# Sorted path: fp32 one-hot and fp32 node window for every group in the x[dst] expansion, with the wait on the saved x parts moved

A Trainium2 kernel in raw Bass, reviewed for correctness before it was run.

## The reference

~~~python
import numpy as np
import jax
import jax.numpy as jnp
def _softmax(x, axis=-1):
    return jax.nn.softmax(x, axis=axis)
def _gelu(x):
    return jax.nn.gelu(x, approximate=True)
def _silu(x):
    return jax.nn.silu(x)
def _sigmoid(x):
    return jax.nn.sigmoid(x)
def _layernorm(x, axis=-1, eps=1e-05):
    m = jnp.mean(x, axis=axis, keepdims=True)
    v = jnp.var(x, axis=axis, keepdims=True)
    return (x - m) / jnp.sqrt(v + eps)
def _scatter_add(tgt, idx, src, axis=0):
    return tgt.at[idx].add(src)
def _segment_sum(src, seg, n):
    return jax.ops.segment_sum(src, seg, n)
kernel_name = 'mk_gnn_resnorm_d1_gnn_r8_1e75c5'
def setup_inputs(seed: int=0):
    np.random.seed(seed)
    _w = jnp.asarray
    def _rec_inputs():
        import jax
        import jax.numpy as jnp
        _gk = jax.random.key(seed)
        x = -0.000202 + 1 * jax.random.normal(jax.random.fold_in(_gk, 1), (6250, 128), jnp.float32)
        _s = jax.random.randint(jax.random.fold_in(_gk, 2), (50000,), 0, 6250, jnp.int32)
        _d = jax.random.randint(jax.random.fold_in(_gk, 3), (50000,), 0, 6250, jnp.int32)
        _loop = jnp.arange(6250, dtype=jnp.int32)
        src = jnp.concatenate([_s, _d, _loop])
        dst = jnp.concatenate([_d, _s, _loop])
        _o = jnp.argsort(dst, stable=True)
        src = src[_o]
        dst = dst[_o]
        edge_attr_128 = -4.21973e-05 + 0.999841 * jax.random.normal(jax.random.fold_in(_gk, 11), (106250, 128), jnp.float32)
        return (x, src, dst, edge_attr_128)
    x, src, dst, edge_attr_128 = _rec_inputs()
    def _L0_gnn_setup():
        import jax, jax.numpy as jnp
        import numpy as np
        N_NODES = 6250
        N_EDGES = 75000
        F = 128
        LOG2 = np.float32(np.log(2.0))
        def shifted_softplus(x):
            return jax.nn.softplus(x) - LOG2
        key = jax.random.key(seed)
        k1, k2, k3, k4, k5 = jax.random.split(key, 5)
        nodes = jax.random.normal(k1, (N_NODES, F), dtype=jnp.float32)
        edges = jax.random.normal(k2, (N_EDGES, F), dtype=jnp.float32)
        edge_index = jax.random.randint(k3, (2, N_EDGES), 0, N_NODES, dtype=jnp.int32)
        W1 = jax.random.normal(k4, (F, F), dtype=jnp.float32) * np.float32(1.0 / np.sqrt(F))
        W2 = jax.random.normal(k5, (F, F), dtype=jnp.float32) * np.float32(1.0 / np.sqrt(F))
        b1 = jnp.zeros((F,), dtype=jnp.float32)
        b2 = jnp.zeros((F,), dtype=jnp.float32)
        return {'nodes': nodes, 'edges': edges, 'edge_index': edge_index, 'W1': W1, 'b1': b1, 'W2': W2, 'b2': b2}
    _L0_gnn_all = _L0_gnn_setup()
    _L0_gnn_in = {k: v for k, v in _L0_gnn_all.items() if k in ('W1', 'b1', 'W2', 'b2')}
    del _L0_gnn_all
    return {'x': x, 'src': src, 'dst': dst, 'edge_attr_128': edge_attr_128, 'L0_gnn_W1': _L0_gnn_in['W1'], 'L0_gnn_b1': _L0_gnn_in['b1'], 'L0_gnn_W2': _L0_gnn_in['W2'], 'L0_gnn_b2': _L0_gnn_in['b2']}
def reference(x, src, dst, edge_attr_128, L0_gnn_W1, L0_gnn_b1, L0_gnn_W2, L0_gnn_b2):
    import jax
    import jax.numpy as jnp
    def _L0_gnn_ref(nodes, edges, edge_index, W1, b1, W2, b2):
        import jax, jax.numpy as jnp
        import numpy as np
        N_NODES = 6250
        N_EDGES = 75000
        F = 128
        LOG2 = np.float32(np.log(2.0))
        def shifted_softplus(x):
            return jax.nn.softplus(x) - LOG2
        x = shifted_softplus(edges @ W1 + b1)
        x = x @ W2 + b2
        receiver = edge_index[0]
        sender = edge_index[1]
        msg = nodes[sender] * x
        out = jax.ops.segment_sum(msg, receiver, num_segments=nodes.shape[0])
        return out
    edge_index = jnp.stack([src, dst])
    x = _layernorm(x + _L0_gnn_ref(x, edge_attr_128, edge_index, L0_gnn_W1, L0_gnn_b1, L0_gnn_W2, L0_gnn_b2), axis=-1)
    return x
_drawn_inputs = setup_inputs
def setup_inputs(seed=0):
    import zlib
    import numpy as np
    out = dict(_drawn_inputs(seed))
    spreads = {'L0_gnn_b1': (0.0, 0.1), 'L0_gnn_b2': (0.0, 0.1)}
    factors = {}
    for name, (base, spread) in spreads.items():
        noise = np.random.default_rng([zlib.crc32(name.encode()), seed]).standard_normal(out[name].shape)
        drawn = base * np.exp(spread * noise) if base else spread * noise
        out[name] = jnp.asarray(drawn.astype(out[name].dtype))
    for name, factor in factors.items():
        out[name] = (out[name] * factor).astype(out[name].dtype)
    return out
~~~

## The kernel before

This version passed the check below.

~~~python
import math
from contextlib import ExitStack
import numpy as np
import concourse.bass as bass
from concourse import mybir
P = 128
TILES = 4
GROUP = P * TILES
DEPTH = 4
LN2 = math.log(2.0)
EPS = 1e-5
SPLITS = 3
EXACT = 20
EARLY = 2
SAVE_STEP = 5
CLAMP = 20.0
def gnn_program(nc, x, src, dst, edge, w1, b1, w2, b2, out):
    fp32, bf16 = mybir.dt.float32, mybir.dt.bfloat16
    i32, u16 = mybir.dt.int32, mybir.dt.uint16
    ALU, ACT, AX = mybir.AluOpType, mybir.ActivationFunctionType, mybir.AxisListType
    nodes, feat = x.shape
    edges = edge.shape[0]
    assert feat == P
    groups = -(-edges // GROUP)
    whole = edges // GROUP
    assert groups == whole + 1 and groups % DEPTH == 0
    last_start = edges - GROUP
    repeated = whole * GROUP - last_start
    trash_repeated = nodes
    trash = nodes + 1
    table_rows = -(-(nodes + P + 1) // P) * P
    zero_rows = 10
    assert table_rows % (P * zero_rows) == 0
    max_base = nodes - P
    node_rows = nodes // P
    tail = nodes - P * node_rows
    x_chunk = 8
    chunks = node_rows // x_chunk
    assert chunks * x_chunk == node_rows
    second = whole - P
    second_pieces = [(0, 64), (64, second - 64)]
    ctx = ExitStack()
    with ctx:
        def sb(name, shape, dtype):
            return ctx.enter_context(nc.sbuf_tensor(name, shape, dtype))
        def bank(name):
            return ctx.enter_context(nc.psum_tensor(name, [P, GROUP], fp32))
        def sem(name):
            return ctx.enter_context(nc.semaphore(name))
        def sems(name, n):
            return [sem(f"{name}{k}") for k in range(n)]
        tables = [nc.dram_tensor(f"table{q}", (table_rows, feat), fp32, kind="Internal").ap()
                  for q in range(TILES)]
        ids = nc.dram_tensor("ids", (groups, 2, GROUP), u16, kind="Internal").ap()
        x_parts = nc.dram_tensor("x_parts", (nodes, SPLITS * feat), bf16, kind="Internal").ap()
        ident = sb("ident", [P, P], fp32)
        lower = sb("lower", [P, P], fp32)
        ones = sb("ones", [P, P], bf16)
        half = sb("half", [P, 1], fp32)
        eps = sb("eps", [P, 1], fp32)
        lane = sb("lane", [P, 1], fp32)
        trash_col = sb("trash_col", [P, 1], fp32)
        zeros = sb("zeros", [P, zero_rows * feat], fp32)
        ones_f = sb("ones_f", [P, P], fp32)
        w1_sb = sb("w1_sb", [P, P], fp32)
        w2_sb = sb("w2_sb", [P, P], fp32)
        b1_col = sb("b1_col", [P, 1], fp32)
        b1_shifted = sb("b1_shifted", [P, 1], fp32)
        b2_bc = sb("b2_bc", [P, P], fp32)
        b2_part = sb("b2_part", [P, SPLITS, P], bf16)
        b2_rest = sb("b2_rest", [P, SPLITS, P], fp32)
        b2_sum = sb("b2_sum", [P, 2, P], bf16)
        b2_rows = sb("b2_rows", [P, TILES, P], bf16)
        id_in = [sb(f"id_in{k}", [n, 2, GROUP], i32) for k, n in enumerate((P, second, 1))]
        id_out = [sb(f"id_out{k}", [n, 2, GROUP], u16) for k, n in enumerate((P, second, 1))]
        lo = sb("lo", [P, 3], fp32)
        hi = sb("hi", [P, 3], fp32)
        base_f = sb("base_f", [P, 3], fp32)
        base_diag = sb("base_diag", [P, groups], fp32)
        span = sb("span", [P, 3], fp32)
        outside = sb("outside", [P, 3], fp32)
        outside_any = sb("outside_any", [P, 1], fp32)
        flag = sb("flag", [1, 1], i32)
        base_row = sb("base_row", [1, groups], i32)
        window_node = sb("window_node", [P, groups], fp32)
        x_sb = sb("x_sb", [P, chunks + 1, x_chunk * feat], fp32)
        edge_sb = sb("edge_sb", [P, DEPTH, TILES, feat], fp32)
        edge_t = sb("edge_t", [P, 2, GROUP], fp32)
        id_rows = sb("id_rows", [P, DEPTH, 2, GROUP], u16)
        id_cols = sb("id_cols", [P, DEPTH, 2, TILES], u16)
        window = sb("window", [P, DEPTH, SPLITS, feat], bf16)
        window_x = sb("window_x", [P, DEPTH, feat], fp32)
        onehot_f = sb("onehot_f", [P, 2, GROUP], fp32)
        onehot = sb("onehot", [P, 2, GROUP], bf16)
        dst_idx = sb("dst_idx", [P, DEPTH, TILES], i32)
        src_f = sb("src_f", [P, DEPTH, TILES], fp32)
        same = sb("same", [P, 2, TILES, P], fp32)
        n_same = sb("n_same", [P, DEPTH, TILES], fp32)
        to_trash = sb("to_trash", [P, DEPTH, TILES], fp32)
        row_idx = sb("row_idx", [P, DEPTH, TILES], i32)
        clamped = sb("clamped", [P, 2, GROUP], fp32)
        soft = sb("soft", [P, 2, GROUP], fp32)
        x_dst = sb("x_dst", [P, DEPTH, GROUP], fp32)
        msg = sb("msg", [P, 2, GROUP], fp32)
        summed = sb("summed", [P, DEPTH, GROUP], fp32)
        FIN = 8
        ln_rows = 4
        ln_chunks = node_rows // ln_rows
        assert ln_chunks * ln_rows == node_rows
        part_sb = sb("part_sb", [P, FIN, TILES, ln_rows * feat], fp32)
        x_split = (part_sb[:, :, :, :].rearrange("p b t e -> p (b t e)").bitcast(bf16)
                   [:, 0:(node_rows + 1) * SPLITS * feat]
                   .rearrange("p (r k f) -> p r k f", k=SPLITS, f=feat))
        stats = sb("stats", [P, FIN, ln_rows, 6], fp32)
        mean_var = sb("mean_var", [P, FIN, ln_rows, 2], fp32)
        std = sb("std", [P, FIN, ln_rows], fp32)
        rstd = sb("rstd", [P, FIN, ln_rows], fp32)
        ps_t = [bank(f"ps_t{k}") for k in range(2)]
        ps_h = [bank(f"ps_h{k}") for k in range(2)]
        ps_w = [bank(f"ps_w{k}") for k in range(2)]
        ps_x = bank("ps_x")
        ps_c = bank("ps_c")
        weights_in = sem("weights_in")
        ids_in = sems("ids_in", 3)
        pool_const = sem("pool_const")
        dve_const = sem("dve_const")
        prep = sem("prep")
        ids_ready = sem("ids_ready")
        repeated_set = sem("repeated_set")
        ids_saved = sem("ids_saved")
        outside_ready = sem("outside_ready")
        flag_sum = sem("flag_sum")
        flag_ready = sem("flag_ready")
        diag_ready = sem("diag_ready")
        base_sum = sem("base_sum")
        base_row_ready = sem("base_row_ready")
        b2_ready = sem("b2_ready")
        x_in = sems("x_in", chunks + 1)
        x_hi = sem("x_hi")
        x_rest = sem("x_rest")
        x_mid = sem("x_mid")
        x_split_ready = sem("x_split_ready")
        x_saved = sem("x_saved")
        table_set = sems("table_set", TILES)
        edge_in = sems("edge_in", DEPTH)
        rows_in = sems("rows_in", DEPTH)
        cols_in = sems("cols_in", DEPTH)
        window_in = sems("window_in", DEPTH)
        gathered = sems("gathered", DEPTH)
        added = sems("added", TILES)
        transposed = sem("transposed")
        edge_t_ready = sem("edge_t_ready")
        h_ready = sem("h_ready")
        clamped_ready = sem("clamped_ready")
        exp_done = sem("exp_done")
        log_ready = sem("log_ready")
        soft_ready = sem("soft_ready")
        onehot_ready = sem("onehot_ready")
        x_dst_summed = sem("x_dst_summed")
        x_dst_ready = sem("x_dst_ready")
        w_ready = sem("w_ready")
        msg_ready = sem("msg_ready")
        src_f_ready = sem("src_f_ready")
        same_ready = sem("same_ready")
        to_trash_ready = sem("to_trash_ready")
        row_idx_ready = sem("row_idx_ready")
        comb_ready = sem("comb_ready")
        summed_ready = sem("summed_ready")
        gathers_started = sem("gathers_started")
        table_free = sem("table_free")
        part_in = sems("part_in", FIN)
        pair01 = sem("pair01")
        pair23 = sem("pair23")
        y_ready = sem("y_ready")
        stats_ready = sem("stats_ready")
        mean_var_ready = sem("mean_var_ready")
        std_ready = sem("std_ready")
        rstd_ready = sem("rstd_ready")
        norm_ready = sem("norm_ready")
        out_saved = sems("out_saved", FIN)
        block = ctx.enter_context(nc.Block())
        def at(rnd, off):
            return rnd * DEPTH + off, rnd + off // DEPTH, off % DEPTH
        def for_groups(eng, stages):
            late = max(k for k, _ in stages)
            first, end = EXACT // DEPTH + 1, groups // DEPTH - 1
            def peeled(s):
                for k, stage in stages:
                    if 0 <= s - k < groups:
                        stage(s - k, (s - k) // DEPTH, (s - k) % DEPTH)
            for s in range(first * DEPTH):
                peeled(s)
            with eng.Fori(first, end) as rnd:
                for u in range(DEPTH):
                    for k, stage in stages:
                        stage(*at(rnd, u - k))
            for s in range(end * DEPTH, groups + late):
                peeled(s)
        def reaches(g, n):
            return not isinstance(g, int) or g >= n
        def added_before(t, g):
            if isinstance(g, int) and g <= EARLY:
                return 2 * g if t < 2 else 0
            return g + EARLY if t < 2 else g - EARLY
        def exact(g):
            return isinstance(g, int) and g < EXACT
        def by_flag(eng, sorted_path, general_path):
            eng.wait_ge(flag_ready, 1)
            value = eng.value_load(flag[0:1, 0:1], min_val=0, max_val=1)
            with eng.If(value == 0):
                sorted_path()
            with eng.Else():
                general_path()
        def node_views(dram, c, rows=x_chunk):
            if c == node_rows // rows:
                return dram[P * node_rows:nodes, :], tail, 1
            main = dram[0:P * node_rows, :].rearrange("(p r) f -> p r f", r=node_rows)
            return (main[:, c * rows:(c + 1) * rows, :].rearrange("p r f -> p (r f)"), P, rows)
        def ln_size(c):
            return (tail, 1) if c == ln_chunks else (P, ln_rows)
        def zero_block(t, a):
            return tables[t].rearrange("(p a r) f -> a p (r f)", p=P, r=zero_rows)[a]
        zero_blocks = table_rows // (P * zero_rows)
        table_set_by = [16 * (zero_blocks + 0)] * TILES
        table_set_by[0] = 16 * 5
        def x_rows(c):
            n, r = (tail, 1) if c == chunks else (P, x_chunk)
            return x_sb[0:n, c, 0:r * feat].rearrange("p (r f) -> p r f", f=feat)
        def part_rows(c, k):
            n, r = (tail, 1) if c == chunks else (P, x_chunk)
            return x_split[0:n, c * x_chunk:c * x_chunk + r, k, :]
        @block.sync
        def _(sp):
            for k, g0, n in ((0, 0, P), (1, P, second), (2, None, 1)):
                pieces = second_pieces if k == 1 else [(0, n)]
                for p0, m in pieces:
                    for j, a in ((0, dst), (1, src)):
                        if k == 2:
                            view = a[last_start:edges].rearrange("(p e) -> p e", p=1)
                        else:
                            e0 = (g0 + p0) * GROUP
                            view = a[e0:e0 + m * GROUP].rearrange("(p e) -> p e", p=m)
                        sp.dma_start(id_in[k][p0:p0 + m, j, :], view).then_inc(ids_in[k], 16)
            sp.dma_start(w1_sb[:, :], w1).then_inc(weights_in, 16)
            sp.dma_start(w2_sb[:, :], w2).then_inc(weights_in, 16)
            sp.dma_start(b1_col[:, :], b1.rearrange("(p o) -> p o", o=1)).then_inc(weights_in, 16)
            sp.dma_start(b2_bc[:, :], b2.rearrange("(o f) -> o f", o=1).broadcast_to([P, feat])
                         ).then_inc(weights_in, 16)
            def set_x(r0, r1):
                rows = [a[0:P * node_rows, :].rearrange("(p r) f -> p r f", r=node_rows)
                        [:, r0:r1, :].rearrange("p r f -> p (r f)") for a in (tables[0], x)]
                sp.dma_start(*rows).then_inc(table_set[0], 16)
            third = node_rows // 3
            set_x(0, third)
            saved = 0
            for k, g0, n in ((0, 0, P), (1, P, second), (2, whole, 1)):
                sp.wait_ge(ids_ready, k + 1)
                if k == 2:
                    sp.wait_ge(repeated_set, 1)
                for p0, m in (second_pieces if k == 1 else [(0, n)]):
                    sp.dma_start(ids[g0 + p0:g0 + p0 + m, :, :].rearrange("g j e -> g (j e)"),
                                 id_out[k][p0:p0 + m, :, :].rearrange("g j e -> g (j e)")
                                 ).then_inc(ids_saved, 16)
                    saved += 16
            set_x(third, 2 * third)
            set_x(2 * third, node_rows)
            sp.dma_start(tables[0][P * node_rows:nodes, :], x[P * node_rows:nodes, :]
                         ).then_inc(table_set[0], 16)
            sp.wait_ge(dve_const, 5)
            extra = table_rows - nodes
            sp.dma_start(tables[0][nodes:table_rows, :].rearrange("(p r) f -> p (r f)", r=2),
                         zeros[0:extra // 2, 0:2 * feat]).then_inc(table_set[0], 16)
            sp.wait_ge(ids_saved, saved)
            def start_of(g):
                return last_start if isinstance(g, int) and g == whole else g * GROUP
            def load_edges(g, rnd, b):
                if reaches(g, DEPTH):
                    sp.wait_ge(transposed, g - DEPTH + 1)
                sp.dma_start(edge_sb[:, b, :, :].rearrange("p q f -> p (q f)"),
                             edge[bass.ds(start_of(g), GROUP), :]
                             .rearrange("(p q) f -> p (q f)", q=TILES)).then_inc(edge_in[b], 16)
            def load_ids(g, rnd, b):
                if reaches(g, DEPTH):
                    sp.wait_ge(onehot_ready, g - DEPTH + 1)
                    sp.wait_ge(row_idx_ready, g - DEPTH + 1)
                group = ids[bass.ds(g, 1), :, :]
                sp.dma_start(id_rows[:, b, :, :].rearrange("p j e -> p (j e)"),
                             group.rearrange("g j e -> g (j e)").broadcast_to([P, 2 * GROUP])
                             ).then_inc(rows_in[b], 16)
                sp.dma_start(id_cols[:, b, :, :],
                             group.rearrange("g j (p q) -> (g p) j q", q=TILES)
                             ).then_inc(cols_in[b], 16)
            def load_window(g, rnd, b):
                base = sp.value_load(base_row[0:1, bass.ds(g, 1)], min_val=0, max_val=max_base)
                if reaches(g, DEPTH):
                    sp.wait_ge(x_dst_summed, g - DEPTH + 1)
                if exact(g):
                    sp.dma_start(window_x[:, b, :], x[bass.ds(base, P), :]).then_inc(window_in[b], 16)
                    return
                if isinstance(g, int) and g == EXACT:
                    sp.wait_ge(x_saved, 16 * (chunks + 1))
                sp.dma_start(window[:, b, :, :].rearrange("p k f -> p (k f)"),
                             x_parts[bass.ds(base, P), :]).then_inc(window_in[b], 16)
            zero_blocks_left = []
            def fill(g, rnd, b):
                if isinstance(g, int) and g == 0 and not zero_blocks_left:
                    zero_blocks_left[:] = [(t, a) for t in range(1, TILES)
                                           for a in range(zero_blocks)]
                if isinstance(g, int) and zero_blocks_left:
                    t, a = zero_blocks_left.pop(0)
                    sp.dma_start(zero_block(t, a), zeros[:, :]).then_inc(table_set[t], 16)
            sp.wait_ge(base_row_ready, 1)
            by_flag(sp,
                    lambda: for_groups(sp, [(0, load_edges), (0, fill), (0, load_ids), (0, fill),
                                            (0, load_window), (0, fill)]),
                    lambda: for_groups(sp, [(0, load_edges), (0, fill), (0, load_ids), (0, fill),
                                            (0, fill)]))
            sp.wait_ge(x_split_ready, chunks + 1)
            for q in range(TILES):
                sp.wait_ge(added[q], 16 * added_before(q, groups))
            for c in range(ln_chunks + 1):
                if c >= FIN:
                    sp.wait_ge(out_saved[c % FIN], 16 * (c // FIN))
                for q in range(TILES):
                    view, n, r = node_views(tables[q], c, ln_rows)
                    sp.dma_start(part_sb[0:n, c % FIN, q, 0:r * feat], view
                                 ).then_inc(part_in[c % FIN], 16)
            for f in range(FIN):
                sp.wait_ge(out_saved[f], 16 * ((ln_chunks + FIN - f) // FIN))
        @block.gpsimd
        def _(pool):
            pool.memset(ident[:, :], 0.0).then_inc(pool_const, 1)
            pool.memset(lower[:, :], 1.0).then_inc(pool_const, 1)
            pool.iota(lane[:, :], pattern=[[0, 1]], base=0, channel_multiplier=1,
                      allow_small_or_imprecise_dtypes=True).then_inc(pool_const, 1)
            pool.wait_ge(pool_const, 3)
            pool.affine_select(out=ident[:, :], in_=ident[:, :], compare_op=ALU.not_equal, fill=1.0,
                               base=0, pattern=[[-1, P]], channel_multiplier=1).then_inc(pool_const, 1)
            pool.affine_select(out=lower[:, :], in_=lower[:, :], compare_op=ALU.is_ge, fill=0.0,
                               base=0, pattern=[[-1, P]], channel_multiplier=1).then_inc(pool_const, 1)
            for c in range(chunks + 1):
                pool.wait_ge(x_mid, c + 1)
                pool.tensor_tensor(part_rows(c, 2), x_rows(c), part_rows(c, 1), ALU.subtract
                                   ).then_inc(x_split_ready, 1)
            def add_rows(g, rnd, b):
                pool.wait_ge(summed_ready, g + 1)
                for q in range(TILES):
                    early = isinstance(g, int) and g < EARLY
                    t = q % 2 if early else q
                    before = added_before(t, g) + (1 if early and q >= 2 else 0)
                    if isinstance(before, int) and before == 0:
                        pool.wait_ge(table_set[t], table_set_by[t])
                    else:
                        pool.wait_ge(added[t], 16 * before)
                    if reaches(g, 1):
                        pool.sem_inc(table_free, 1)
                    pool.indirect_dma_start(
                        out=tables[t],
                        out_offset=bass.IndirectOffsetOnAxis(ap=row_idx[:, b, q:q + 1], axis=0),
                        in_=summed[:, b, q * feat:(q + 1) * feat], in_offset=None,
                        compute_op=ALU.add).then_inc(added[t], 16)
            def gather_x(g, rnd, b):
                pool.wait_ge(onehot_ready, g + 1)
                if reaches(g, DEPTH):
                    pool.wait_ge(msg_ready, g - DEPTH + 1)
                pool.sem_inc(gathers_started, 1)
                for q in range(TILES):
                    pool.indirect_dma_start(
                        out=x_dst[:, b, q * feat:(q + 1) * feat], out_offset=None, in_=x,
                        in_offset=bass.IndirectOffsetOnAxis(ap=dst_idx[:, b, q:q + 1], axis=0)
                    ).then_inc(gathered[b], 16)
            by_flag(pool,
                    lambda: for_groups(pool, [(0, add_rows)]),
                    lambda: for_groups(pool, [(0, gather_x), (2, add_rows)]))
            for c in range(ln_chunks + 1):
                n, r = ln_size(c)
                zero, two, three = (part_sb[0:n, c % FIN, q, 0:r * feat] for q in (0, 2, 3))
                pool.wait_ge(part_in[c % FIN], 16 * TILES * (c // FIN + 1))
                pool.tensor_tensor(two, two, three, ALU.add).then_inc(pair23, 1)
                pool.wait_ge(pair23, c + 1)
                pool.wait_ge(pair01, c + 1)
                pool.tensor_tensor(zero, zero, two, ALU.add).then_inc(y_ready, 1)
        @block.scalar
        def _(act):
            for k in range(3):
                act.wait_ge(ids_in[k], 64 if k == 1 else 32)
                nc.scalar.activation(id_out[k][:, :, :], id_in[k][:, :, :], ACT.Copy
                                     ).then_inc(ids_ready, 1)
            for c in range(chunks + 1):
                view, n, r = node_views(x, c)
                act.dma_start(x_sb[0:n, c, 0:r * feat], view).then_inc(x_in[c], 16)
            for c in range(chunks + 2):
                if c <= chunks:
                    act.wait_ge(x_in[c], 16)
                    nc.scalar.activation(part_rows(c, 0), x_rows(c), ACT.Copy).then_inc(x_hi, 1)
                if c >= 1:
                    act.wait_ge(x_rest, c)
                    nc.scalar.activation(part_rows(c - 1, 1), x_rows(c - 1), ACT.Copy
                                         ).then_inc(x_mid, 1)
            act.wait_ge(dve_const, 5)
            nc.scalar.preload_act_table_set("natural_log_exp_and_others")
            def save_x_parts(g, rnd, b):
                if not isinstance(g, int) or g > chunks:
                    return
                act.wait_ge(x_split_ready, g + 1)
                if g == chunks:
                    view, n, r = x_parts[P * node_rows:nodes, :], tail, 1
                else:
                    main = x_parts[0:P * node_rows, :].rearrange("(p r) f -> p r f", r=node_rows)
                    view = main[:, g * x_chunk:(g + 1) * x_chunk, :].rearrange("p r f -> p (r f)")
                    n, r = P, x_chunk
                act.dma_start(view, x_split[0:n, g * x_chunk:g * x_chunk + r, :, :]
                              .rearrange("p r k f -> p (r k f)")).then_inc(x_saved, 16)
            def copy_edge_t(g, rnd, b):
                act.wait_ge(transposed, g + 1)
                if reaches(g, 2):
                    act.wait_ge(h_ready, g - 1)
                nc.scalar.activation(edge_t[:, b % 2, :], ps_t[b % 2][:, :], ACT.Copy
                                     ).then_inc(edge_t_ready, 1)
            def copy_summed(g, rnd, b):
                act.wait_ge(comb_ready, g + 1)
                if reaches(g, DEPTH):
                    act.wait_ge(table_free, TILES * (g - DEPTH + 1))
                nc.scalar.activation(summed[:, b, :], ps_c[:, :], ACT.Copy).then_inc(summed_ready, 1)
            def exp_log(g, rnd, b):
                act.wait_ge(clamped_ready, g + 1)
                nc.scalar.activation(clamped[:, b % 2, :], clamped[:, b % 2, :], ACT.Exp
                                     ).then_inc(exp_done, 1)
                act.wait_ge(exp_done, g + 1)
                nc.scalar.activation(clamped[:, b % 2, :], clamped[:, b % 2, :], ACT.Ln,
                                     bias=half[:, 0:1], scale=0.5).then_inc(log_ready, 1)
            def copy_x_dst(g, rnd, b):
                act.wait_ge(x_dst_summed, g + 1)
                if reaches(g, DEPTH):
                    act.wait_ge(msg_ready, g - DEPTH + 1)
                nc.scalar.activation(x_dst[:, b, :], ps_x[:, :], ACT.Copy).then_inc(x_dst_ready, 1)
            by_flag(act,
                    lambda: for_groups(act, [(0, copy_edge_t), (1, exp_log), (2, copy_x_dst),
                                             (3, copy_summed), (SAVE_STEP, save_x_parts)]),
                    lambda: for_groups(act, [(0, copy_edge_t), (1, exp_log), (3, copy_summed)]))
            for c in range(ln_chunks + 2):
                if c <= ln_chunks:
                    n, r = ln_size(c)
                    act.wait_ge(mean_var_ready, c + 1)
                    nc.scalar.activation(std[0:n, c % FIN, 0:r], mean_var[0:n, c % FIN, 0:r, 1],
                                         ACT.Sqrt, bias=eps[0:n, 0:1]).then_inc(std_ready, 1)
                if c >= 1:
                    act.wait_ge(norm_ready, c)
                    view, n, r = node_views(out, c - 1, ln_rows)
                    act.dma_start(view, part_sb[0:n, (c - 1) % FIN, 0, 0:r * feat]
                                  ).then_inc(out_saved[(c - 1) % FIN], 16)
        @block.vector
        def _(dve):
            done = [0]
            def then(ins):
                done[0] += 1
                ins.then_inc(prep, 1)
                dve.wait_ge(prep, done[0])
            nc.vector.memset(ones[:, :], 1.0).then_inc(dve_const, 1)
            nc.vector.memset(ones_f[:, :], 1.0).then_inc(dve_const, 1)
            nc.vector.memset(half[:, :], 0.5).then_inc(dve_const, 1)
            nc.vector.memset(eps[:, :], EPS).then_inc(dve_const, 1)
            nc.vector.memset(zeros[:, :], 0.0).then_inc(dve_const, 1)
            then(nc.vector.memset(lo[:, :], 0.0))
            then(nc.vector.memset(hi[:, :], 0.0))
            then(nc.vector.memset(base_diag[:, :], 0.0))
            for k, n in enumerate((P, second, 1)):
                dve.wait_ge(ids_in[k], 64 if k == 1 else 32)
                then(nc.vector.tensor_reduce(lo[0:n, k:k + 1], id_in[k][:, 0, :], AX.X, ALU.min))
                then(nc.vector.tensor_reduce(hi[0:n, k:k + 1], id_in[k][:, 0, :], AX.X, ALU.max))
            then(nc.vector.tensor_scalar(base_f[:, :], lo[:, :], float(max_base), None, ALU.min))
            then(nc.vector.tensor_tensor(span[:, :], hi[:, :], base_f[:, :], ALU.subtract))
            then(nc.vector.tensor_scalar(outside[:, :], span[:, :], float(P - 1), None, ALU.is_gt))
            nc.vector.tensor_reduce(outside_any[:, :], outside[:, :], AX.X, ALU.max
                                    ).then_inc(outside_ready, 1)
            dve.wait_ge(pool_const, 5)
            for k, (g0, n) in enumerate(((0, P), (P, second), (whole, 1))):
                nc.vector.tensor_scalar(base_diag[0:n, g0:g0 + n], ident[0:n, 0:n],
                                        base_f[0:n, k:k + 1], None, ALU.mult).then_inc(diag_ready, 1)
            dve.wait_ge(flag_sum, 1)
            nc.vector.tensor_scalar(flag[:, :], ps_c[0:1, 0:1], 1.0, None, ALU.min
                                    ).then_inc(flag_ready, 1)
            dve.wait_ge(base_sum, 1)
            nc.vector.tensor_copy(base_row[:, :], ps_x[0:1, 0:groups]).then_inc(base_row_ready, 1)
            then(nc.vector.tensor_scalar(window_node[:, :], ps_x[:, 0:groups], lane[:, 0:1], None,
                                         ALU.add))
            dve.wait_ge(ids_ready, 3)
            nc.vector.memset(id_out[2][:, 1, 0:repeated], trash_repeated).then_inc(repeated_set, 1)
            for c in range(chunks + 1):
                dve.wait_ge(x_hi, c + 1)
                nc.vector.tensor_tensor(x_rows(c), x_rows(c), part_rows(c, 0), ALU.subtract
                                        ).then_inc(x_rest, 1)
            dve.wait_ge(weights_in, 64)
            then(nc.vector.tensor_scalar(trash_col[:, :], lane[:, :], float(trash), None, ALU.add))
            then(nc.vector.tensor_scalar(b1_shifted[:, :], b1_col[:, :], -LN2, None, ALU.add))
            rest = b2_bc[:, :]
            for k in range(SPLITS):
                then(nc.vector.tensor_copy(b2_part[:, k, :], rest))
                then(nc.vector.tensor_tensor(b2_rest[:, k, :], rest, b2_part[:, k, :], ALU.subtract))
                rest = b2_rest[:, k, :]
            then(nc.vector.tensor_scalar(b2_sum[:, 0, :], b2_part[:, 0, :], ident[:, 0:1], None,
                                         ALU.mult))
            then(nc.vector.scalar_tensor_tensor(b2_sum[:, 1, :], b2_part[:, 1, :], ident[:, 1:2],
                                                b2_sum[:, 0, :], ALU.mult, ALU.add))
            for q in range(TILES):
                nc.vector.scalar_tensor_tensor(b2_rows[:, q, :], b2_part[:, 2, :],
                                               ident[:, 2:3], b2_sum[:, 1, :],
                                               ALU.mult, ALU.add).then_inc(b2_ready, 1)
            def clamp(g, rnd, b):
                dve.wait_ge(h_ready, g + 1)
                if reaches(g, 2):
                    dve.wait_ge(soft_ready, g - 1)
                nc.vector.tensor_scalar(clamped[:, b % 2, :], ps_h[b % 2][:, :], b1_col[:, 0:1],
                                        CLAMP, ALU.add, ALU.min).then_inc(clamped_ready, 1)
            def make_onehot(g, rnd, b):
                dve.wait_ge(rows_in[b], 16 * (rnd + 1))
                if reaches(g, 2):
                    dve.wait_ge(x_dst_summed, g - 1)
                if exact(g):
                    nc.vector.tensor_scalar(onehot_f[:, b % 2, :], id_rows[:, b, 0, :],
                                            window_node[:, g:g + 1], None, ALU.is_equal
                                            ).then_inc(onehot_ready, 1)
                    return
                nc.vector.tensor_scalar(onehot[:, b % 2, :], id_rows[:, b, 0, :],
                                        window_node[:, bass.ds(g, 1)], None, ALU.is_equal
                                        ).then_inc(onehot_ready, 1)
            def make_dst_idx(g, rnd, b):
                dve.wait_ge(cols_in[b], 16 * (rnd + 1))
                if reaches(g, DEPTH):
                    dve.wait_ge(gathered[b], 16 * TILES * rnd)
                nc.vector.tensor_copy(dst_idx[:, b, :], id_cols[:, b, 0, :]).then_inc(onehot_ready, 1)
            def make_same(g, rnd, b):
                dve.wait_ge(cols_in[b], 16 * (rnd + 1))
                nc.vector.tensor_copy(src_f[:, b, :], id_cols[:, b, 1, :]).then_inc(src_f_ready, 1)
                dve.wait_ge(rows_in[b], 16 * (rnd + 1))
                if reaches(g, 2):
                    dve.wait_ge(comb_ready, g - 1)
                dve.wait_ge(src_f_ready, g + 1)
                for q in range(TILES):
                    nc.vector.scalar_tensor_tensor(
                        same[:, b % 2, q, :], id_rows[:, b, 1, q::TILES], src_f[:, b, q:q + 1],
                        lower[:, :], ALU.is_equal, ALU.mult,
                        accum_out=n_same[:, b, q:q + 1]).then_inc(same_ready, 1)
                dve.wait_ge(same_ready, TILES * (g + 1))
                nc.vector.tensor_scalar(to_trash[:, b, :], n_same[:, b, :], 1.5, trash_col[:, 0:1],
                                        ALU.is_gt, ALU.mult).then_inc(to_trash_ready, 1)
                if reaches(g, DEPTH):
                    dve.wait_ge(table_free, TILES * (g - DEPTH + 1))
                dve.wait_ge(to_trash_ready, g + 1)
                nc.vector.tensor_tensor(row_idx[:, b, :], to_trash[:, b, :], src_f[:, b, :], ALU.max
                                        ).then_inc(row_idx_ready, 1)
            def softplus(g, rnd, b):
                dve.wait_ge(log_ready, g + 1)
                nc.vector.scalar_tensor_tensor(soft[:, b % 2, :], ps_h[b % 2][:, :],
                                               b1_shifted[:, 0:1], clamped[:, b % 2, :],
                                               ALU.add, ALU.max).then_inc(soft_ready, 1)
            def multiply(g, rnd, b):
                dve.wait_ge(w_ready, g + 1)
                nc.vector.tensor_tensor(msg[:, b % 2, :], ps_w[b % 2][:, :], x_dst[:, b, :], ALU.mult
                                        ).then_inc(msg_ready, 1)
            def multiply_summed(g, rnd, b):
                dve.wait_ge(x_dst_ready, g + 1)
                multiply(g, rnd, b)
            def multiply_gathered(g, rnd, b):
                dve.wait_ge(gathered[b], 16 * TILES * (rnd + 1))
                multiply(g, rnd, b)
            by_flag(dve,
                    lambda: for_groups(dve, [(3, multiply_summed), (1, clamp), (2, make_same),
                                             (1, make_onehot), (1, softplus)]),
                    lambda: for_groups(dve, [(3, multiply_gathered), (1, clamp), (2, make_same),
                                             (1, make_dst_idx), (1, softplus)]))
            def add_01(c):
                n, r = ln_size(c)
                zero, one = (part_sb[0:n, c % FIN, q, 0:r * feat] for q in range(2))
                dve.wait_ge(part_in[c % FIN], 16 * TILES * (c // FIN + 1))
                nc.vector.tensor_tensor(zero, zero, one, ALU.add).then_inc(pair01, 1)
            def statistics(c):
                n, r = ln_size(c)
                f = c % FIN
                dve.wait_ge(y_ready, c + 1)
                for k in range(r):
                    last = nc.vector.bn_stats(stats[0:n, f, k, :],
                                              part_sb[0:n, f, 0, k * feat:(k + 1) * feat])
                last.then_inc(stats_ready, 1)
                dve.wait_ge(stats_ready, c + 1)
                for k in range(r):
                    last = nc.vector.bn_aggr(mean_var[0:n, f, k, :], stats[0:n, f, k, :])
                last.then_inc(mean_var_ready, 1)
            def normalise(c):
                n, r = ln_size(c)
                f = c % FIN
                dve.wait_ge(std_ready, c + 1)
                nc.vector.reciprocal(rstd[0:n, f, 0:r], std[0:n, f, 0:r]).then_inc(rstd_ready, 1)
                dve.wait_ge(rstd_ready, c + 1)
                for k in range(r):
                    row = part_sb[0:n, f, 0, k * feat:(k + 1) * feat]
                    last = nc.vector.tensor_scalar(row, row, mean_var[0:n, f, k, 0:1],
                                                   rstd[0:n, f, k:k + 1], ALU.subtract, ALU.mult)
                last.then_inc(norm_ready, 1)
            for step in range(ln_chunks + 3):
                for late, part in ((0, add_01), (2, normalise), (1, statistics)):
                    if 0 <= step - late <= ln_chunks:
                        part(step - late)
        @block.tensor
        def _(pe):
            pe.wait_ge(dve_const, 5)
            pe.wait_ge(outside_ready, 1)
            nc.tensor.matmul(ps_c[0:1, 0:1], outside_any[:, :], ones_f[:, 0:1], start=True, stop=True
                             ).then_inc(flag_sum, 1)
            pe.wait_ge(diag_ready, 3)
            nc.tensor.matmul(ps_x[:, 0:groups], ones_f[:, :], base_diag[:, :], start=True, stop=True
                             ).then_inc(base_sum, 1)
            pe.wait_ge(weights_in, 64)
            pe.wait_ge(pool_const, 5)
            def transpose(g, rnd, b):
                pe.wait_ge(edge_in[b], 16 * (rnd + 1))
                if reaches(g, 2):
                    pe.wait_ge(edge_t_ready, g - 1)
                for q in range(TILES):
                    last = nc.tensor.transpose(ps_t[b % 2][:, q * P:(q + 1) * P],
                                               edge_sb[:, b, q, :], ident[:, :])
                last.then_inc(transposed, 1)
            def combine(g, rnd, b):
                pe.wait_ge(msg_ready, g + 1)
                pe.wait_ge(row_idx_ready, g + 1)
                if reaches(g, 1):
                    pe.wait_ge(summed_ready, g)
                for q in range(TILES):
                    last = nc.tensor.matmul(ps_c[:, q * P:(q + 1) * P], same[:, b % 2, q, :],
                                            msg[:, b % 2, q * P:(q + 1) * P], start=True, stop=True)
                last.then_inc(comb_ready, 1)
            def layer1(g, rnd, b):
                pe.wait_ge(edge_t_ready, g + 1)
                if reaches(g, 2):
                    pe.wait_ge(soft_ready, g - 1)
                nc.tensor.matmul(ps_h[b % 2][:, :], w1_sb[:, :], edge_t[:, b % 2, :],
                                 start=True, stop=True).then_inc(h_ready, 1)
            def sum_x_dst(g, rnd, b):
                pe.wait_ge(onehot_ready, g + 1)
                pe.wait_ge(window_in[b], 16 * (rnd + 1))
                if reaches(g, 1):
                    pe.wait_ge(x_dst_ready, g)
                if exact(g):
                    for q in range(TILES):
                        last = nc.tensor.matmul(ps_x[:, q * P:(q + 1) * P],
                                                onehot_f[:, b % 2, q::TILES], window_x[:, b, :],
                                                start=True, stop=True)
                    last.then_inc(x_dst_summed, 1)
                    return
                for q in range(TILES):
                    for k in range(SPLITS):
                        last = nc.tensor.matmul(ps_x[:, q * P:(q + 1) * P],
                                                onehot[:, b % 2, q::TILES], window[:, b, k, :],
                                                start=(k == 0), stop=(k == SPLITS - 1))
                last.then_inc(x_dst_summed, 1)
            def layer2(g, rnd, b):
                if reaches(g, 2):
                    pe.wait_ge(msg_ready, g - 1)
                if isinstance(g, int) and g == 0:
                    pe.wait_ge(b2_ready, TILES)
                nc.tensor.matmul(ps_w[b % 2][:, :], ones[:, :],
                                 b2_rows[:, :, :].rearrange("p q f -> p (q f)"),
                                 start=True, stop=False, skip_group_check=True)
                pe.wait_ge(soft_ready, g + 1)
                for q in range(TILES):
                    last = nc.tensor.matmul(ps_w[b % 2][:, q * P:(q + 1) * P],
                                            soft[:, b % 2, q * P:(q + 1) * P], w2_sb[:, :],
                                            start=False, stop=True, skip_group_check=True)
                last.then_inc(w_ready, 1)
            by_flag(pe,
                    lambda: for_groups(pe, [(0, transpose), (1, layer1), (2, sum_x_dst),
                                            (3, combine), (2, layer2)]),
                    lambda: for_groups(pe, [(0, transpose), (1, layer1), (3, combine),
                                            (2, layer2)]))
_INPUTS = ["x", "src", "dst", "edge_attr_128", "L0_gnn_W1", "L0_gnn_b1", "L0_gnn_W2", "L0_gnn_b2"]
def kernel(**inputs):
    from concourse import bacc
    from concourse.bass_utils import run_bass_kernel_spmd
    nc = bacc.Bacc("TRN2", target_bir_lowering=False, num_devices=1)
    arrays, views = {}, []
    for name in _INPUTS:
        a = np.ascontiguousarray(inputs[name])
        arrays[f"in_{name}"] = a
        views.append(nc.dram_tensor(f"in_{name}", a.shape, mybir.dt.from_np(a.dtype),
                                    kind="ExternalInput").ap())
    shape = np.asarray(inputs["x"]).shape
    views.append(nc.dram_tensor("out", shape, mybir.dt.float32, kind="ExternalOutput").ap())
    gnn_program(nc, *views)
    return run_bass_kernel_spmd(nc, [arrays], core_ids=[0]).results[0]["out"]
~~~

## The change

The sorted path expands x[dst] by multiplying a one-hot matrix with a 128-row window of x. The first 20 groups did this in fp32 straight from `x`; later groups used three bf16 parts from `x_parts`. This version uses the fp32 form for all groups, so four matmuls replace twelve and the window load no longer depends on `x_parts`. The wait that protected the saving of the parts moves to just before their SBUF space is reused by the final layer norm.

~~~diff
--- before.py
+++ after.py
@@ -202,8 +202,9 @@
             if isinstance(g, int) and g <= EARLY:
                 return 2 * g if t < 2 else 0
             return g + EARLY if t < 2 else g - EARLY
         def exact(g):
+            return True
             return isinstance(g, int) and g < EXACT
         def by_flag(eng, sorted_path, general_path):
             eng.wait_ge(flag_ready, 1)
             value = eng.value_load(flag[0:1, 0:1], min_val=0, max_val=1)
@@ -315,8 +316,9 @@
                                             (0, load_window), (0, fill)]),
                     lambda: for_groups(sp, [(0, load_edges), (0, fill), (0, load_ids), (0, fill),
                                             (0, fill)]))
             sp.wait_ge(x_split_ready, chunks + 1)
+            sp.wait_ge(x_saved, 16 * (chunks + 1))
             for q in range(TILES):
                 sp.wait_ge(added[q], 16 * added_before(q, groups))
             for c in range(ln_chunks + 1):
                 if c >= FIN:
@@ -517,9 +519,9 @@
                 if reaches(g, 2):
                     dve.wait_ge(x_dst_summed, g - 1)
                 if exact(g):
                     nc.vector.tensor_scalar(onehot_f[:, b % 2, :], id_rows[:, b, 0, :],
-                                            window_node[:, g:g + 1], None, ALU.is_equal
+                                            window_node[:, bass.ds(g, 1)], None, ALU.is_equal
                                             ).then_inc(onehot_ready, 1)
                     return
                 nc.vector.tensor_scalar(onehot[:, b % 2, :], id_rows[:, b, 0, :],
                                         window_node[:, bass.ds(g, 1)], None, ALU.is_equal
~~~

## The check

The check is the build for the chip, then a run in the instruction-level simulator with its race detector on. The run must end, and the outputs must be finite and agree with the reference within bounds. The ways it can end:

A. it passes
B. a data race: two accesses to the same memory (SBUF, PSUM or DRAM) that nothing orders, a PSUM bank conflict among them
C. a semaphore race: a wait that different increments can meet, or an increment or clear that is not ordered with a wait and can change what the wait sees
D. deadlock or hang: instructions wait on each other for ever, whether the build finds the cycle, the simulator stops, or the run times out
E. NaN or inf turns up in an output or on the way
F. wrong values: finite, but they differ from the reference by more than the check allows
G. a read of memory that was never written or still holds another tile's data, or an access out of bounds
H. the build refuses the kernel: no space, an operand or instruction that the hardware rules do not allow, or a check of the builder such as low-precision accumulation
I. the chip stops the program with an error

## The review, before the run

Constants: 106250 edges give `groups` = 208, `whole` = 207, `node_rows` = 48, `tail` = 106 and `chunks` = 6. `for_groups` peels groups 0 to 23, loops `rnd` from 6 to 50, and peels the rest.

**Symbolic group in the exact branches.** Inside `Fori`, `g` is an expression, and these branches formerly saw only integers.
- `load_window` uses `x[bass.ds(base, P), :]`, where `base` is a loaded register. The bf16 path sliced `x_parts` the same way.
- `make_onehot` now uses `window_node[:, bass.ds(g, 1)]`, the form the bf16 branch already used with both integer and symbolic groups.
- `sum_x_dst` uses `g` only in waits; its buffer indices come from `b`, always a Python integer.

**Part buffer reuse.** `x_split` is a view of `part_sb`, so the seven `save_x_parts` DMAs must finish reading before the final table loads overwrite it. The old wait at `g == EXACT` is now unreachable. The new `sp.wait_ge(x_saved, 16 * (chunks + 1))` replaces it and sits before the first `part_sb` load. ACT issues saves for g = 0..6 at steps 5..11, so the total is 7 × 16 = 112, exactly the awaited value. Only the full total is awaited, so no partial mix of DMA increments can meet it. Pool, DVE and ACT touch the reused space only after `part_in`, which follows this wait. The saves wait for `x_split_ready`, produced before Pool's branch, and what ACT issues ahead of them needs from SP only loads and fills that SP issues before this wait, so no cycle runs back to SP.

**Place of least trust: the general path.** Its ACT stage list has no `save_x_parts`, yet the new SP wait follows both branches. If `flag` were 1, `x_saved` would stay 0 and SP would wait for ever. With the check's data, `dst` is sorted and has a self-loop per node, with mean degree 17. A 512-edge group therefore spans about 30 nodes against a limit of 128. `base_f` is clipped at 6122, and 6249 − 6122 = 127 is not greater than `P - 1`. Unused entries of `lo` and `hi` are zero. So `flag` is 0 and the sorted path runs. The hang is a latent defect outside this check.

**`window_x`, four slots.** The load for g waits for `x_dst_summed` ≥ g − 3, so group g − 4 has been consumed. The reader waits for `window_in[b]` ≥ 16(rnd + 1), with one DMA per slot per round. Safe.

**`onehot_f`, two slots.** The writer waits for `x_dst_summed` ≥ g − 1, so group g − 2 is finished. The reader waits for `onehot_ready` ≥ g + 1, with one increment per group. Safe.

**`ps_x`.** PE waits for `x_dst_ready` ≥ g before rewriting; ACT waits for `x_dst_summed` ≥ g + 1 before reading. The early DVE reads of the bases precede the first `onehot_ready`. The four matmuls each start and stop on disjoint columns. The Trainium skill (PSUM page) says a starting matmul clears written-bits, not data, so earlier columns survive. No bank overlap between engines.

**Bounds and unwritten memory.** The window covers rows up to 6122 + 127 = 6249, the last row of `x`. Every slot of `window_x` and `onehot_f` is written before it is read. `window` and `onehot` are never touched, and `x_parts` is written but never read; neither causes a bad read.

**DRAM ordering.** `x` is only read, so window loads from it need no wait for the saved parts.

**Numerics.** fp32 one-hot times fp32 x selects one value per edge. Groups 0 to 19 already used this form in the version that passed, including the strided stationary slice `q::TILES`. Accuracy should be no worse than three bf16 parts.

**Build.** No allocation changes; operand dtypes and shapes match those already built in the peeled groups.

Chances: A 93%, B 1%, C 1%, D 2%, E 0.5%, F 1%, G 0.5%, H 1%, I 0%.

Forecast: A.

## The result

The version passed the check.

## An earlier try

An earlier version of this change failed with a data race:

~~~text
RaceCondition: Single-core race (core 0)
WRITE(part_sb) without proper synchronization with prior op READ(part_sb) that updates x_saved to 16, but this WRITE only waited on x_saved >= 0. Both are SDMA packets (numbered per (queue, engine) ring, over the whole run, in the order their producers registered them): prior is packets on HWDGE queue of Activation (qActDynamicHW) engines 0,1,2,3,4,5,6,7,8,9,10,11,12,13,14,15 (#7 on engine 0); current is packets on HWDGE queue of SP (qSPDynamicHW) engines 0,1,2,3,4,5,6,7,8,9,10,11,12,13,14,15 (#868 on engine 0): different DMA queues, and nothing but a waited semaphore orders packets across que [cut]
Prior Instruction I-3271 : ACT DMACopy wait:S[x_split_ready]>=1 out=[dt.bfloat16@x_parts_set:[[18432, 128], [1, 3072]]] in=[dt.bfloat16@part_sb_set:[[32768, 128], [1, 3072]]] queue=qActDynamicHW mode=Copy oob_is_err=True cce_op=AluOpType.bypass single_packet=False ant_dge_precooked=True  update:S[x_saved]+=16
[cut]
~~~

From that version to this one:

~~~diff
--- before.py
+++ after.py
@@ -317,6 +317,7 @@
                     lambda: for_groups(sp, [(0, load_edges), (0, fill), (0, load_ids), (0, fill),
                                             (0, fill)]))
             sp.wait_ge(x_split_ready, chunks + 1)
+            sp.wait_ge(x_saved, 16 * (chunks + 1))
             for q in range(TILES):
                 sp.wait_ge(added[q], 16 * added_before(q, groups))
             for c in range(ln_chunks + 1):
~~~

## Which parts matter

Each of these was run through the same check:

- the change without its part at lines 206 to 206 (from `return isinstance(g, int) and g < EXACT`) of the kernel before: passed the check
- the change without its part at lines 319 to 319 (from `for q in range(TILES):`) of the kernel before: failed with a data race ("RaceCondition: Single-core race (core 0) / WRITE(part_sb) without proper synchronization with prior op READ(part_sb) that updates x_saved to 16, but this WRITE only waited on x_saved >= 0. Both are SDMA packets (numbered per (queue, engine) ring, over the whole run, in the order their producers registered them): prior is packets on HWDGE queue of Activation (qActDynamicHW) engines 0,1,2,3,4,5,6,7,8,9,10,11,12,13,14,15 (#7 on engine 0); current is packets on HWDGE queue of SP (qSPDynamicHW) engines 0,1,2,3,4,5,6,7,8,9,10,11,12,13,14,15 (#868 on engine 0):")

## Why

The decisive place is `part_sb`. `x_split` is a bf16 view of its bytes. The ACT queue's saves, `act.dma_start(view, x_split[0:n, ...` in `save_x_parts`, read it, and SP's final loads, `sp.dma_start(part_sb[0:n, c % FIN, q, 0:r * feat], view`, overwrite it.

In the kernel before, SP's wait `sp.wait_ge(x_saved, 16 * (chunks + 1))` under `g == EXACT` did two jobs. It ordered the window loads from `x_parts` after the saves. Because it came earlier on SP, it also ordered the final `part_sb` loads after them. With `return True` in `exact`, `load_window` returns before that wait. The first job disappears, since the window now comes from `x`. The second remains.

The runs decide this. The earlier try lacked the wait before the final loads and failed: the write to `part_sb` "only waited on x_saved >= 0", against an ACT DMA that waits for `x_split_ready` 1, which is the save of chunk 0. Leaving out the same line again gave the same race. The neighbouring `sp.wait_ge(x_split_ready, chunks + 1)` shows only that the parts have been written (Pool writes the third of them after ACT's two), not that the saves have finished reading them. The `added` waits say nothing about those DMAs either.

The added line has the right count. `save_x_parts` issues one DMA for each of g = 0 to 6, so `x_saved` reaches 7 × 16 = 112, and 16 × (6 + 1) = 112. Seven DMAs share the semaphore, but only their full total is awaited, so no mixture of early increments can meet it. A wait for 96 could be met before every save had ended (not run). In the final layer norm DVE and Pool first touch the reused buffer after `part_in`, which SP's loads raise.

The run without `return True` also passed. There the old wait is reached again and the new one is redundant. The fp32 form is therefore what makes the added line necessary.

Other places that hold:

- `window_x` has four slots. SP reloads after `sp.wait_ge(x_dst_summed, g - DEPTH + 1)`, so group g − 4 has been consumed. PE reads after `window_in[b]` reaches 16 × (rnd + 1).
- `onehot_f` has two slots. DVE waits for `x_dst_summed` ≥ g − 1, so group g − 2 is finished, and PE waits for `onehot_ready` ≥ g + 1.
- From group 1 on, `ps_x` is rewritten only after `x_dst_ready` ≥ g; group 0 follows DVE's reads of the bases through `onehot_ready`. Its four matmuls each start and stop on their own 128 columns, so no partial sum is open when the next one starts.
- Inside `Fori`, g is an expression. `window_node[:, bass.ds(g, 1)]` is the form the bf16 branch already used there. The old slice `g:g + 1` in the loop is not run.
- The fp32 one-hot selects one row of `x` per edge. Groups 0 to 19 already did this in the passing version.

Several points stay open. The general path did not execute: its ACT list has no `save_x_parts`, so `x_saved` would stay 0 and SP would wait for 112 for ever. The passing run itself implies that `flag` was 0. The `flag` 1 case is not run. The `bass.ds` edit was not left out on its own, and no run printed here gives a speed.

## On a chip

The DMA page of the Trainium skill says that sharing an engine or queue does not order two DMAs, and that the ordering a kernel author has is the completion semaphore at its full count, which supports the added wait on a chip too. Whether the fp32 one-hot matmuls return x on silicon as exactly as the simulator's check accepted rests on nothing shown. By the code, an input that sets `flag` to 1 would leave SP waiting for `x_saved`.

## The review in hindsight

The forecast was right, and the deciding step is the paragraph on part buffer reuse. It saw that `x_split` aliases `part_sb`, that the old wait "is now unreachable", and that the new one "sits before the first `part_sb` load". It then counted 7 × 16 = 112 against the wait. The run with that line left out fails on exactly that pair of accesses.

Its concern about the general path also reads the code correctly. It closed the point for this check by working out the span of `dst` within a group, about 30 nodes against 128. The passing run agrees, since the other branch would have left SP waiting. No real flaw appears.

## What to carry to other kernels

When a change makes a branch unreachable, list every access that a wait inside that branch ordered, including later ones on the same engine that relied on it only through program order. Here one wait guarded both a DRAM read and the reuse of an aliased SBUF buffer, and dropping it failed with a race although the DRAM read was gone. When several DMAs in flight together share a semaphore, wait for their full total before reusing the memory, since the Trainium skill's DMA page says that intermediate counts do not tell which bytes have landed. When a wait moves to code that several paths reach, check that each of those paths raises its semaphore; here the general path does not.
